# A change to a kernel

A Trainium2 kernel in raw Bass. Each change is traced through the code before it is run; then its result is given, and at the end why.

## The inputs

From the reference program:

~~~python
kernel_name = 'mk_perceiver_d2_seqx_r4_9baca3'
~~~

The reference program's inputs, by name, type and shape:

~~~text
x: float32 [1, 128, 256]
ctx_1024: float32 [1, 12544, 256]
mask_BxSxS2_bf1: bool [1, 128, 12544]
L0_xattn_Wq: float32 [256, 256]
L0_xattn_Wkv: float32 [256, 512]
L0_xattn_Wo: float32 [256, 256]
L0_attn_Wq: float32 [256, 768]
L0_attn_Wk: float32 [256, 768]
L0_attn_Wv: float32 [256, 1536]
L0_attn_Wg: float32 [256, 1536]
L0_attn_Wo: float32 [1536, 256]
L0_attn_conv_q: float32 [768, 4]
L0_attn_conv_k: float32 [768, 4]
L0_attn_conv_v: float32 [1536, 4]
L0_attn_Wgk: float32 [256, 12]
L0_attn_Wb: float32 [256, 12]
L0_attn_b_b: float32 [12]
L0_attn_A_log: float32 [12]
L0_attn_dt_bias: float32 [12]
L0_attn_g_norm_weight: float32 [128]
L0_ffn_router_w: float32 [8, 256]
L0_ffn_router_b: float32 [8]
L0_ffn_expert_w: float32 [8, 256, 256]
L0_ffn_expert_b: float32 [8, 256]
L1_xattn_Wq: float32 [256, 256]
L1_xattn_bq: float32 [256]
L1_xattn_Wk: float32 [256, 256]
L1_xattn_bk: float32 [256]
L1_xattn_Wv: float32 [256, 256]
L1_xattn_bv: float32 [256]
L1_attn_Wqkv: float32 [768, 256]
L1_attn_Wout: float32 [256, 256]
L1_attn_Wgate: float32 [256, 256]
L1_attn_bgate: float32 [256]
L1_attn_decay_param: float32 [16]
L1_ffn_Wg: float32 [256, 8]
L1_ffn_bg: float32 [8]
L1_ffn_We: float32 [8, 256, 256]
L1_ffn_be: float32 [8, 256]
~~~

## The kernel

This version passes the check below. Parts that the changes do not touch are left out, as marked.

~~~python
from contextlib import ExitStack
import concourse.bass as bass
from concourse import mybir
F32 = mybir.dt.float32
BF16 = mybir.dt.bfloat16
U8 = mybir.dt.uint8
ALU = mybir.AluOpType
ACT = mybir.ActivationFunctionType
AX = mybir.AxisListType
P = 128
D = 256
DC = D // P
M = 12544
CT = 7
CH = CT * P
HCH = CH // 2
NCH = M // CH
LN_EPS = 1e-5
MASKED = float(2.0 ** 100)
LOWEST = -float(2.0 ** 101)
H0, D0 = 4, 64
S0 = D0 ** -0.5
H1, D1 = 16, 16
S1 = D1 ** -0.5
K_TERM = (0, 1, 0, 1, 2, 0)
Q_TERM = (0, 0, 1, 1, 0, 2)
NJ = len(K_TERM)
KROWS = NJ * D1
KONES = KROWS + 3
NH, DK, DV = 12, 64, 128
KB = NH * DK // P
VB = NH * DV // P
CB = 2 * KB + VB
TAPS = 4
GH = 4
NG = NH // GH
LEVELS = (1, 2, 4, 8, 16, 32, 64)
E = 8
HL, DL = 16, 16
def build(nc, a, out):
    sems = {}
    counts = {}
    ctx = ExitStack()
    def S(name):
        if name not in sems:
            sems[name] = nc.alloc_semaphore(name)
        return sems[name]
    def renew(keep):
        old = [sems.pop(name) for name in list(sems) if name not in keep]
        counts.clear()
        nc.clear_and_free_semaphores(old)
        with nc.Block() as block:
            @block.gpsimd
            def _(pool):
                pool.nop()
    def some(value):
        return not (isinstance(value, int) and value <= 0)
    def nth(name):
        counts[name] = counts.get(name, 0) + 1
        return counts[name]
    def bc(ap, axis, shape):
        return ap.unsqueeze(axis).to_broadcast(shape)
    def wcols(w, c=DC):
        return w.rearrange("(c p) n -> p c n", c=c)
    def sb(st, name, shape, dt=F32):
        return st.enter_context(nc.sbuf_tensor(name, shape, dt))
    def maximum(dve, x, c, s, mx, top, run, dm, neg, n3, reads):
        dve.wait_ge(S("smread" + x), reads * (c + 1))
        dve.tensor_reduce(top[:], mx[:], AX.X, ALU.max).then_inc(S("maxstep" + x), 1)
        dve.wait_ge(S("maxstep" + x), 6 * c + 1)
        dve.tensor_tensor(run[:, s], run[:, 1 - s], top[:], ALU.max).then_inc(S("maxstep" + x), 1)
# ... lines 72 to 83 stand in the diff
        dve.tensor_copy(n3[:, 1], neg[:]).then_inc(S("maxstep" + x), 1)
        dve.wait_ge(S("maxstep" + x), 6 * c + 6)
        dve.tensor_tensor(n3[:, 2], neg[:], n3[:, 1], ALU.subtract).then_inc(S("n3" + x), 1)
    with ctx:
        bank = [ctx.enter_context(nc.psum_tensor(f"bank{i}", [P, 512], F32)) for i in range(8)]
        bankb = [b[:].bitcast(BF16) for b in bank]
        keep = ctx.enter_context(ExitStack())
        xres = sb(keep, "xres", [P, D])
        ident = sb(keep, "ident", [P, P])
        identb = sb(keep, "identb", [P, P], BF16)
        onesb = sb(keep, "onesb", [P, P], BF16)
        tri = sb(keep, "tri", [P, P])
        below = sb(keep, "below", [P, P])
        mhalf = sb(keep, "mhalf", [P, NH])
        eps6 = sb(keep, "eps6", [P, 1])
        stats = sb(keep, "stats", [P, 6])
        mv = sb(keep, "mv", [P, 2])
        rstd = sb(keep, "rstd", [P, 1])
        xn = sb(keep, "xn", [P, D])
        hT = sb(keep, "hT", [P, DC, P])
        def ln_dve(dve, tag):
            dve.bn_stats(stats[:], xres[:]).then_inc(S(tag + "_stats"), 1)
            dve.wait_ge(S(tag + "_stats"), nth(tag + "_stats"))
            dve.bn_aggr(mv[:], stats[:]).then_inc(S(tag + "_var"), 1)
            dve.wait_ge(S(tag + "_var"), nth(tag + "_var"))
            dve.wait_ge(S(tag + "_rstd"), 2)
            dve.tensor_scalar(xn[:], xres[:], mv[:, 0:1], rstd[:, 0:1], ALU.subtract, ALU.mult).then_inc(S(tag + "_xn"), 1)
            dve.wait_ge(S(tag + "_xn"), nth(tag + "_xn"))
        def ln_pool(pool, tag):
            pool.wait_ge(S(tag + "_var"), 1)
            pool.tensor_scalar(rstd[:], mv[:, 1:2], LN_EPS, None, ALU.add).then_inc(S(tag + "_rstd"), 1)
            pool.wait_ge(S(tag + "_rstd"), nth(tag + "_rstd"))
            pool.tensor_tensor(rstd[:], rstd[:], mhalf[:, 0:1], ALU.pow).then_inc(S(tag + "_rstd"), 1)
            pool.wait_ge(S(tag + "_rstd"), nth(tag + "_rstd"))
        def ln_pe(pe, tag, b):
            pe.wait_ge(S(tag + "_xn"), 1)
            for k in range(DC):
                ins = pe.transpose(bank[b][:, k * P:(k + 1) * P], xn[:, k * P:(k + 1) * P], ident[:])
            ins.then_inc(S(tag + "_xnT"), 1)
        def ln_act(act, tag, b):
            act.wait_ge(S(tag + "_xnT"), 1)
            act.copy(hT[:].rearrange("p k t -> p (k t)"), bank[b][:, 0:D]).then_inc(S(tag + "_hT"), 1)
        er = ExitStack()
        ew0 = sb(er, "ew0", [P, E * DC, D])
        gw = ExitStack()
        Wc = sb(gw, "Wc", [P, DC, CB * P])
        Wg = sb(gw, "Wg", [P, DC, NH * DV])
        Wo = sb(gw, "Wo", [P, NH, D])
        Wgb = sb(gw, "Wgb", [P, DC, 2 * NH])
        convw = sb(gw, "convw", [P, CB, TAPS])
        gbias = sb(gw, "gbias", [P, 2 * NH])
        nA = sb(gw, "nA", [P, NH])
        gnw = sb(gw, "gnw", [P, DV])
        def load_delta_weights(eng):
            def get(dst, src):
                eng.dma_start(dst, src).then_inc(S("gw_in"), 16)
            get(Wc[:, :, 0:KB * P], wcols(a["L0_attn_Wq"]))
            get(Wc[:, :, KB * P:2 * KB * P], wcols(a["L0_attn_Wk"]))
            get(Wc[:, :, 2 * KB * P:], wcols(a["L0_attn_Wv"]))
            get(Wg[:], wcols(a["L0_attn_Wg"]))
# ... lines 144 to 175 left out
        junk0 = sb(l0, "junk0", [P, 2, HCH])
# ... lines 177 to 190 left out
        with nc.Block() as block:
# ... lines 192 to 229 left out
            def _(dve):
# ... lines 231 to 235 left out
                for b in range(DC):
                    for e in range(2):
                        r = slice(e * D0, (e + 1) * D0)
                        dve.tensor_scalar(q0[r, b, e, :], bank[1][r, b * P:(b + 1) * P], S0, None,
# ... lines 240 to 257 left out
        PLAN0 = ((("T0",), ("T1",)), (("T2",), ("T3", "K0")), (("K1",), ("S0", "K2")), (("S1", "K3"), ("S2", "S3")),
                 (("S4", "V0"), ("S5",)), (("S6", "S7"), ("V1", "M0")), (("V2",), ("V3",)))
        ALL0 = tuple(op for before, after in PLAN0 for op in before + after)
        def steps(eng, step, last):
            step(0, 0, 0)
            with eng.Fori(0, (NCH - 2) // 2) as i:
                step(i * 2 + 1, 1, i)
                step(i * 2 + 2, 0, i + 1)
            last(NCH - 1, 1, (NCH - 2) // 2)
        with nc.Block() as block:
            @block.sync
            def _(sp):
# ... lines 270 to 287 left out
                with sp.Fori(0, (NCH - 4) // 2) as i:
                    step(i * 2 + 1, 1, i)
                    step(i * 2 + 2, 0, i + 1)
                step(NCH - 3, 1, None)
                rows(NCH - 1, 1)
            @block.tensor
            def _(pe):
                def side(op, c, s, n):
# ... lines 296 to 308 left out
                    elif op[0] == "K":
                        half, b = k // 2, k % 2
                        pe.wait_ge(S("ctxT0"), 4 * c + 2 * half + 2)
                        if some(8 * c + k - 1):
                            pe.wait_ge(S("kvread0"), 8 * c + k - 1)
                        for i in range(DC):
                            ins = pe.matmul(bank[KV[k % 2]][:, 0:HCH], Wkv0[:, i, b * P:(b + 1) * P],
                                            ctxT0[:, i, half * HCH:(half + 1) * HCH], start=(i == 0), stop=(i == DC - 1))
                        ins.then_inc(S("kv0"), 1)
                    elif op[0] == "S":
                        half, h = k // H0, k % H0
                        pe.wait_ge(S("kvread0"), 8 * c + 2 * half + h // 2 + 1)
# ... lines 321 to 324 left out
                        pe.matmul(bank[SM[k % 2]][:, 0:HCH], q0[:, h // 2, h % 2, :],
                                  kT0[:, s, h // 2, half * HCH:(half + 1) * HCH],
                                  start=True, stop=True).then_inc(S("sm0"), 1)
                    elif op[0] == "V":
# ... lines 329 to 341 left out
                def scores(c, s, n, t):
                    tile = slice(t * P, (t + 1) * P)
# ... lines 344 to 378 left out
                for op in ALL0:
                    side(op, 0, 0, 0)
                def step(c, s, n, ahead=True):
                    scores(c, s, n, 0)
                    if not (isinstance(c, int) and c == 0):
                        turn(c - 1)
                    for t in range(CT):
                        if t + 1 < CT:
                            scores(c, s, n, t + 1)
                        for op in PLAN0[t][0] if ahead else ():
                            side(op, c + 1, 1 - s, n + s)
                        values(c, s, t)
                        for op in PLAN0[t][1] if ahead else ():
                            side(op, c + 1, 1 - s, n + s)
                steps(pe, step, lambda c, s, n: step(c, s, n, False))
                turn(NCH - 1)
            @block.vector
            def _(dve):
                def side(op, c, s, n):
# ... lines 398 to 405 left out
                    elif op[0] == "S":
                        half, h = k // H0, k % H0
# ... lines 408 to 411 left out
                        dve.tensor_tensor_reduce(out=junk0[:, k % 2], in0=bank[SM[k % 2]][:, 0:HCH],
                                                 in1=pen0[:, s, half * HCH:(half + 1) * HCH], scale=1.0,
                                                 scalar=LOWEST, op0=ALU.add, op1=ALU.max,
                                                 accum_out=mx0[:, h, half:half + 1]).then_inc(S("smread0"), 1)
                    elif op[0] == "M":
# ... lines 417 to 432 left out
                for op in ALL0:
                    side(op, 0, 0, 0)
                def step(c, s, n):
                    for op in ALL0:
                        side(op, c + 1, 1 - s, n + s)
                        if op == "T1":
                            penalty(c + 1, 1 - s, n + s)
                        if op == "T2" and not (isinstance(c, int) and c == 0):
                            rescale(c - 1, 1 - s)
                steps(dve, step, lambda c, s, n: rescale(c - 1, 1 - s))
                rescale(NCH - 1, 1)
            @block.scalar
            def _(act):
                def side(op, c, s, n):
                    k = int(op[1:])
                    if op[0] == "K":
                        half, b = k // 2, k % 2
# ... lines 450 to 452 left out
                        act.copy(kT0[:, s, b, half * HCH:(half + 1) * HCH],
                                 bank[KV[k % 2]][:, 0:HCH]).then_inc(S("kvread0"), 1)
                    elif op[0] == "V":
# ... lines 456 to 462 left out
                    elif op[0] == "M":
# ... lines 464 to 479 left out
                for op in ALL0:
                    side(op, 0, 0, 0)
                def step(c, s, n, ahead=True):
                    if not (isinstance(c, int) and c == 0):
                        read_out(c - 1)
                    softmax(c, s, 0)
                    for t in range(CT):
                        if t + 1 < CT:
                            softmax(c, s, t + 1)
                        for op in PLAN0[t][0] + PLAN0[t][1] if ahead else ():
                            side(op, c + 1, 1 - s, n + s)
                steps(act, step, lambda c, s, n: step(c, s, n, False))
                read_out(NCH - 1)
# ... lines 493 to 497 left out
        half = sb(gd, "half", [P, 2])
# ... lines 499 to 506 left out
        R = sb(gd, "R", [P, 2, NH, P])
# ... lines 508 to 521 left out
        X, U = R[:, 0], R[:, 1]
        Z, dl = sq, rs
        def hb(g):
            return slice(g * GH, (g + 1) * GH)
        def b4(i):
            return bank[i][:].rearrange("p (h t) -> p h t", h=GH)
        with nc.Block() as block:
            @block.gpsimd
            def _(pool):
# ... lines 531 to 552 left out
                pool.memset(half[:], 0.0).then_inc(S("masks"), 1)
                pool.wait_ge(S("masks"), nth("masks"))
                for e in range(2):
                    r = slice(e * DK, (e + 1) * DK)
                    pool.memset(blk64[r, r], 1.0).then_inc(S("masks"), 1)
                    pool.wait_ge(S("masks"), nth("masks"))
                    pool.memset(half[r, e:e + 1], 1.0).then_inc(S("masks"), 1)
# ... lines 560 to 584 left out
            def _(dve):
# ... lines 586 to 638 left out
                for e in range(2):
                    dve.tensor_scalar(kv_[:, :, e], cv[:, KB:2 * KB], half[:, e:e + 1], None, ALU.mult).then_inc(S("kz"), 1)
# ... lines 641 to 649 left out
                for g in range(NG):
                    dve.wait_ge(S("A"), g + 1)
                    dve.tensor_tensor(X[:, hb(g)], A[:, hb(g)], bc(pair[:], 1, [P, GH, P]), ALU.mult).then_inc(S("XU"), 1)
                    dve.wait_ge(S("XU"), nth("XU"))
                    dve.tensor_tensor(X[:, hb(g)], bc(ident[:], 1, [P, GH, P]), X[:, hb(g)], ALU.subtract).then_inc(S("XU"), 1)
# ... lines 655 to 658 left out
                    dve.tensor_tensor(U[:, hb(g)], bc(ident[:], 1, [P, GH, P]), U[:, hb(g)], ALU.subtract).then_inc(S("XU"), 1)
# ... lines 660 to 669 left out
                for n in range(1, len(LEVELS) - 1):
                    for g in range(NG):
                        dve.wait_ge(S("XZ"), NG * (n - 1) + g + 1)
                        dve.tensor_tensor(X[:, hb(g)], X[:, hb(g)], b4(3 + g), ALU.subtract).then_inc(S("X"), 1)
                        dve.wait_ge(S("ZU"), NG * (n - 1) + g + 1)
                        dve.tensor_tensor(U[:, hb(g)], U[:, hb(g)], b4(g), ALU.subtract).then_inc(S("U"), 1)
                for g in range(NG):
                    dve.wait_ge(S("dmm"), g + 1)
                    dve.wait_ge(S("w"), g + 1)
                    dve.tensor_tensor(dl[:, hb(g)], w[:, hb(g)], b4(g), ALU.subtract).then_inc(S("dl"), 1)
# ... lines 680 to 684 left out
                dve.tensor_reduce(ss[:], at[:], AX.X, ALU.add).then_inc(S("ss"), 1)
# ... lines 686 to 751 left out
            def _(pe):
# ... lines 753 to 822 left out
                for n in range(1, len(LEVELS) - 1):
                    pe.wait_ge(S("Am"), n)
                    for g in range(NG):
                        pe.wait_ge(S("XU"), 4 * (g + 1))
                        if some(NG * (n - 2) + g + 1):
                            pe.wait_ge(S("X"), NG * (n - 2) + g + 1)
                        if some(NG * (n - 2) + g + 1):
                            pe.wait_ge(S("U"), NG * (n - 2) + g + 1)
                        heads(g, g, lambda h: Am[:, n % 2, h], lambda h: X[:, h], "Zmm")
# ... lines 832 to 837 left out
                for g in range(NG):
                    pe.wait_ge(S("U"), NG * (nl - 1) + g + 1)
                    pe.wait_ge(S("X"), NG * (nl - 1) + g + 1)
# ... lines 841 to 864 left out
        def experts(tag, ew, router, router_rows, router_bias, expert_bias, top, last):
# ... lines 866 to 890 left out
            with nc.Block() as block:
# ... lines 892 to 955 left out
                def _(dve):
# ... lines 957 to 961 left out
                    dve.tensor_reduce(best[:], lg[:], AX.X, ALU.max).then_inc(S(n("step")), 1)
                    dve.wait_ge(S(n("step")), nth(n("step")))
                    dve.tensor_scalar(lx[:], lg[:], best[:, 0:1], None, ALU.subtract).then_inc(S(n("shifted")), 1)
                    dve.wait_ge(S(n("shifted")), nth(n("shifted")))
                    dve.wait_ge(S(n("order")), E)
                    for r in range(top):
                        if r:
# ... lines 969 to 971 left out
                            dve.tensor_reduce(best[:], lg[:], AX.X, ALU.max).then_inc(S(n("step")), 1)
# ... lines 973 to 977 left out
                        dve.tensor_reduce(best[:], eq[:], AX.X, ALU.max).then_inc(S(n("step")), 1)
# ... lines 979 to 990 left out
                    dve.tensor_reduce(total[:], ex[:] if top == 1 else wt[:], AX.X, ALU.add).then_inc(S(n("step")), 1)
# ... lines 992 to 1013 left out
        acc1 = sb(xb, "acc1", [P, H1, D1 + 1])
        bv1 = sb(xb, "bv1", [P, D])
        rd1 = sb(xb, "rd1", [P, H1])
        o1 = sb(xb, "o1", [P, D])
        l1 = ExitStack()
        VW = H1 * (D1 + 1) + D1 - 1
        qrows = sb(l1, "qrows", [KONES, 2, H1, P], BF16)
        krows = sb(l1, "krows", [KONES, 2, H1, CH], BF16)
# ... lines 1022 to 1025 left out
        ctxT1 = sb(l1, "ctxT1", [P, 2, DC, CH])
        kf = sb(l1, "kf", [P, 2, HCH])
        kt3 = sb(l1, "kt3", [P, 3, DC, CH], BF16)
        mx1 = sb(l1, "mx1", [P, H1, 2])
        top1 = sb(l1, "top1", [P, H1])
        run1 = sb(l1, "run1", [P, 2, H1])
        dm1 = sb(l1, "dm1", [P, 2, H1])
        f1 = sb(l1, "f1", [P, 2, H1])
        HP = 32
        neg1 = sb(l1, "neg1", [P, H1])
# ... lines 1036 to 1045 left out
        with nc.Block() as block:
            @block.sync
            def _(sp):
# ... lines 1049 to 1053 left out
                sp.dma_start(bv1[:], a["L1_xattn_bv"].partition_broadcast(P)).then_inc(S("bv1_in"), 16)
                sp.dma_start(krows[KROWS:KONES].rearrange("p s h (r c) -> p (s h r) c", c=P),
                             onesb[KROWS:KONES].unsqueeze(1).to_broadcast([3, 2 * H1 * CT, P])
                             ).then_inc(S("krows_ones"), 16)
                sp.wait_ge(S("q3"), 3)
                sp.dma_start(qscr.rearrange("k (b p) q -> p (k b) q", b=DC),
                             q3[:].rearrange("p k b q -> p (k b) q")).then_inc(S("qscr"), 16)
                sp.wait_ge(S("qscr"), 16)
                for s in range(2):
                    for j in range(NJ):
                        sp.dma_start(qrows[j * D1:(j + 1) * D1, s],
                                     qscr[Q_TERM[j]].rearrange("(h d) q -> d h q", d=D1)).then_inc(S("qrows_in"), 16)
            @block.gpsimd
            def _(pool):
                ln_pool(pool, "ln2")
                v = v1[:].rearrange("p s t w -> p (s t) w")
                pool.memset(v[:, :, 0:H1 * (D1 + 1)].rearrange("p t (h d) -> p t h d", h=H1)[:, :, :, D1],
                            1.0).then_inc(S("v1_ones"), 1)
                pool.memset(v[:, :, H1 * (D1 + 1):], 0.0).then_inc(S("v1_ones"), 1)
                pool.memset(n31[:], 0.0).then_inc(S("n31_zero"), 1)
                pool.memset(acc1[:], 0.0).then_inc(S("acc1_zero"), 1)
                pool.memset(run1[:], LOWEST).then_inc(S("run1_lowest"), 1)
            @block.tensor
            def _(pe):
                ln_pe(pe, "ln2", 0)
                pe.wait_ge(S("raw1_in"), 48)
                for w_ in range(3):
                    for k in range(DC):
                        for c in range(DC):
                            ins = pe.transpose(bank[1 + w_][:, (k * DC + c) * P:(k * DC + c + 1) * P],
                                               raw1[:, w_, c, k * P:(k + 1) * P], ident[:])
                    ins.then_inc(S("WT1_psum"), 1)
                pe.wait_ge(S("WT1"), 1)
                pe.wait_ge(S("ln2_hT"), 1)
                for b in range(DC):
                    for k in range(DC):
                        ins = pe.matmul(bank[4][:, b * P:(b + 1) * P], WT1[:, 0, k, b * P:(b + 1) * P], hT[:, k, :],
                                        start=(k == 0), stop=(k == DC - 1))
                ins.then_inc(S("q1_psum"), 1)
            @block.scalar
            def _(act):
                ln_act(act, "ln2", 0)
                for w_ in range(3):
                    act.wait_ge(S("WT1_psum"), w_ + 1)
                    act.copy(WT1[:, w_].rearrange("p k o -> p (k o)"), bank[1 + w_][:]).then_inc(S("WT1"), 1)
            @block.vector
            def _(dve):
                ln_dve(dve, "ln2")
                dve.wait_ge(S("b1_in"), 32)
                dve.wait_ge(S("q1_psum"), 1)
                for b in range(DC):
                    dve.tensor_scalar(qf[:, b], bank[4][:, b * P:(b + 1) * P], b1[:, 0, b:b + 1], S1,
                                                ALU.add, ALU.mult).then_inc(S("qf"), 1)
                    dve.wait_ge(S("qf"), nth("qf"))
                dve.tensor_copy(q3[:, 0], qf[:]).then_inc(S("q3"), 1)
                dve.wait_ge(S("q3"), nth("q3"))
                dve.tensor_tensor(qf[:], qf[:], q3[:, 0], ALU.subtract).then_inc(S("qf"), 1)
                dve.wait_ge(S("qf"), nth("qf"))
                dve.tensor_copy(q3[:, 1], qf[:]).then_inc(S("q3"), 1)
                dve.wait_ge(S("q3"), nth("q3"))
# ... lines 1114 to 1129 stand in the diff
                step(i * 2 + 1, 1, i, True, True)
                step(i * 2 + 2, 0, i + 1, True, True)
            step(NCH - 3, 1, (NCH - 4) // 2, True, True)
            step(NCH - 2, 0, (NCH - 2) // 2, False, True)
            step(NCH - 1, 1, (NCH - 2) // 2, False, False)
        def sides(side, ops, c, s, n, two, one):
            for op in ops:
                if early(op):
                    if two:
                        side(op, c + 2, s, n + 1)
                elif one:
                    side(op, c + 1, 1 - s, n + s)
        with nc.Block() as block:
            @block.sync
            def _(sp):
                def load(c, s):
                    if some(4 * (c - 1)):
                        sp.wait_ge(S("xp1"), 4 * (c - 1))
                    sp.dma_start(ctx1[:, s], chunk_of(c)).then_inc(S(f"ctx1_{s}"), 16)
                def store(c, s, n):
                    sp.wait_ge(S("k31"), 4 * (c + 1))
                    sp.dma_start(kscr[s].rearrange("k (b p) m -> p (k b) m", b=DC),
                                 kt3[:].rearrange("p k b m -> p (k b) m")).then_inc(S(f"kscr_{s}"), 16)
                def gather(c, s, n):
                    used = UNITS * (c - 1)
                    stored = 16 * (n + 1)
                    if not isinstance(used, int):
                        used, stored = sp.snap(used), sp.snap(stored)
                    sp.wait_ge(S(f"kscr_{s}"), stored)
                    if some(used):
                        sp.wait_ge(S("st1"), used)
                    for j in range(NJ):
                        sp.dma_start(krows[j * D1:(j + 1) * D1, s],
                                     kscr[s, K_TERM[j]].rearrange("(h d) m -> d h m", d=D1)
                                     ).then_inc(S(f"krows_{s}"), 16)
                def rows(c, s):
                    sp.wait_ge(S("n3T1"), c + 1)
                    for k in range(3):
                        sp.dma_start(qrows[KROWS + k:KROWS + k + 1, s],
                                     n3T1[k * HP:k * HP + H1, s, :]).then_inc(S(f"mrow1_{s}"), 16)
                load(0, 0)
                load(1, 1)
                sp.dma_start(ew1[:], a["L1_ffn_We"].rearrange("e (c p) d -> p (e c) d", p=P)).then_inc(S("moe1ew_in"), 16)
                for k, name in enumerate(("L1_attn_Wqkv", "L1_attn_Wout", "L1_attn_Wgate")):
                    o = (0, 6, 8, 10)
                    sp.dma_start(lraw[:, o[k]:o[k + 1]], wcols(a[name], o[k + 1] - o[k])).then_inc(S("lraw_in"), 16)
                store(0, 0, 0)
                gather(0, 0, 0)
                load(2, 0)
                store(1, 1, 0)
                gather(1, 1, 0)
                rows(0, 0)
                def step(c, s, n, two, one):
                    if one and not (isinstance(c, int) and c == 0):
                        gather(c + 1, 1 - s, n + s)
                    if two and not (isinstance(c, int) and c == NCH - 3):
                        load(c + 3, 1 - s)
                    if two:
                        store(c + 2, s, n + 1)
                    if one:
                        rows(c + 1, 1 - s)
# ... lines 1191 to 1205 stand in the diff
                    k = int(op[1:])
                    if op[0] == "T":
                        if k == 0:
                            pe.wait_ge(S(f"ctx1_{s}"), 16 * n + 16)
                            if some(c - 1):
                                pe.wait_ge(S("n3T1"), c - 1)
                        if some(4 * c + k):
                            pe.wait_ge(S("ctxT1"), 4 * c + k)
                        h, t0, nt = TG[k]
                        for t in range(nt):
                            ins = pe.transpose(bank[XP1][:, t * P:(t + 1) * P], ctx1[:, s, t0 + t, h * P:(h + 1) * P],
# ... lines 1217 to 1230 stand in the diff
                                            start=(i == 0), stop=(i == DC - 1))
                        ins.then_inc(S("kmm1"), 1)
                    elif op[0] == "S":
# ... lines 1234 to 1251 stand in the diff
                                                ctxT1[:, s, i, (t0 + t) * P:(t0 + t + 1) * P], WT1[:, 2, i, :],
                                                start=(i == 0), stop=(i == DC - 1))
                        ins.then_inc(S("vmm1"), 1)
                    else:
                        pe.wait_ge(S("n31"), c + 1)
                        pe.wait_ge(S("ctxT1"), min(4 * (c + 2), 4 * NCH) if isinstance(c, int) else 4 * (c + 2))
                        pe.transpose(bankb[XP1][0:3 * HP, 0:P], n31[:].rearrange("p k h -> p (k h)"),
                                     identb[:]).then_inc(S("mt1"), 1)
                def scores(c, s, n, u):
                    t, j = u // 4, u % 4
                    if u == 0:
                        pe.wait_ge(S(f"mrow1_{s}"), 48 * n + 48)
                    if some(UNITS * c + u - 1):
                        pe.wait_ge(S("exp1"), UNITS * c + u - 1)
                    for i in range(GH):
                        h = GH * j + i
                        ins = pe.matmul(bank[ST1[u % 2]][:, i * P:(i + 1) * P], krows[:, s, h, t * P:(t + 1) * P],
                                        qrows[:, s, h, :], start=True, stop=True)
                    ins.then_inc(S("st1"), 1)
                def values(c, s, u):
                    t, j = u // 4, u % 4
                    pe.wait_ge(S("exp1"), UNITS * c + u + 1)
# ... lines 1274 to 1280 stand in the diff
                                        v1[:, s, t, h * (D1 + 1):h * (D1 + 1) + 32],
                                        p1[:, u % 4, i * P:(i + 1) * P],
                                        start=(u == 0), stop=(t == CT - 1), skip_group_check=True)
                    ins.then_inc(S("pv1"), 1)
                def turn(c):
                    pe.wait_ge(S("ots1"), c + 1)
                    if some(2 * c):
                        pe.wait_ge(S("acc1"), 2 * c)
                    for j in range(4):
                        ins = pe.transpose(bank[OB1][:, j * P:(j + 1) * P], ots1[:, j * P:(j + 1) * P], ident[:])
                    ins.then_inc(S("ob1"), 1)
                pe.wait_ge(S("qrows_in"), 16 * 2 * NJ)
                pe.wait_ge(S("krows_ones"), 16)
                for c in range(2):
                    for op in ALL1:
                        if early(op):
                            side(op, c, c, 0)
                for op in ALL1:
                    if not early(op):
                        side(op, 0, 0, 0)
                def step(c, s, n, two, one):
                    scores(c, s, n, 0)
                    if not (isinstance(c, int) and c == 0):
                        turn(c - 1)
# ... lines 1305 to 1330 stand in the diff
                def rescale(c, s):
                    dve.wait_ge(S("f1"), c + 1)
                    dve.tensor_tensor(acc1[:], acc1[:], bc(f1[:, s, :], 2, [P, H1, D1 + 1]), ALU.mult).then_inc(S("acc1"), 1)
                    dve.wait_ge(S("acc1"), 2 * c + 1)
                    dve.wait_ge(S("ob1"), c + 1)
                    dve.tensor_tensor(acc1[:], acc1[:],
                                      bank[OB1][:].rearrange("p (h d) -> p h d", h=H1)[:, :, 0:D1 + 1],
                                      ALU.add).then_inc(S("acc1"), 1)
                    dve.wait_ge(S("acc1"), 2 * c + 2)
                for c in range(2):
                    for op in ALL1:
                        if early(op):
                            side(op, c, c, 0)
                for op in ALL1:
                    if not early(op):
                        side(op, 0, 0, 0)
                def step(c, s, n, two, one):
                    if not (isinstance(c, int) and c == 0):
                        rescale(c - 1, 1 - s)
                    sides(side, ALL1, c, s, n, two, one)
                steps1(dve, step)
                rescale(NCH - 1, 1)
            @block.scalar
            def _(act):
                def side(op, c, s, n):
                    k = int(op[1:])
                    if op[0] == "T":
                        h, t0, nt = TG[k]
                        act.wait_ge(S("xp1"), 4 * c + k + 1)
                        if some(4 * (c - 1)):
# ... lines 1361 to 1367 stand in the diff
                            act.wait_ge(S("k31"), 4 * c + k - 1)
                        if some(16 * (n + s)):
                            act.wait_ge(S(f"kscr_{1 - s}"), 16 * (n + s))
                        act.activation(kf[:, k % 2, :], bank[KV1][:, 0:HCH], ACT.Identity, bias=b1[:, 1, b:b + 1])
                        act.activation(kt3[:, 0, b, cols], bank[KV1][:, 0:HCH], ACT.Identity,
                                       bias=b1[:, 1, b:b + 1]).then_inc(S("kread1"), 1)
                    elif op[0] == "V":
                        t0, nt = VG[k]
                        act.wait_ge(S("vmm1"), 4 * c + k + 1)
                        if some(UNITS * (c - 1)):
                            act.wait_ge(S("pv1"), UNITS * (c - 1))
                        act.copy(v1[:, s, t0:t0 + nt, 0:H1 * (D1 + 1)].rearrange("p t (h d) -> p t h d", h=H1)[:, :, :, 0:D1],
                                 bank[KV1][:, 0:nt * D].rearrange("p (t h d) -> p t h d", t=nt, h=H1)
                                 ).then_inc(S("vread1"), 1)
                    elif op[0] == "M":
                        act.wait_ge(S("mt1"), c + 1)
                        act.copy(n3T1[:, s, :], bankb[XP1][0:3 * HP, 0:P]).then_inc(S("n3T1"), 1)
                        act.wait_ge(S("dm1"), c + 1)
                        act.activation(f1[:, s, :], dm1[:, s, :], ACT.Exp).then_inc(S("f1"), 1)
                def softmax(c, s, u):
                    act.wait_ge(S("st1"), UNITS * c + u + 1)
                    if some(UNITS * c + u - 3):
                        act.wait_ge(S("pv1"), UNITS * c + u - 3)
                    act.activation(p1[:, u % 4, :], bank[ST1[u % 2]][:], ACT.Exp).then_inc(S("exp1"), 1)
                def read_out(c):
                    act.wait_ge(S("pv1"), UNITS * (c + 1))
                    if some(c):
                        act.wait_ge(S("ob1"), c)
                    act.copy(ots1[:], bank[OT1][:]).then_inc(S("ots1"), 1)
                for c in range(2):
                    for op in ALL1:
                        if early(op):
                            side(op, c, c, 0)
                for op in ALL1:
                    if not early(op):
                        side(op, 0, 0, 0)
                def step(c, s, n, two, one):
                    if not (isinstance(c, int) and c == 0):
                        read_out(c - 1)
                    softmax(c, s, 0)
# ... lines 1408 to 1414 stand in the diff
        la = ExitStack()
        lT = sb(la, "lT", [P, DC, 10, P])
        dec = sb(la, "dec", [P, DC])
        bg = sb(la, "bg", [P, DC])
        blk16 = sb(la, "blk16", [P, P])
        qkv = sb(la, "qkv", [P, 6, P])
        ng = sb(la, "ng", [P, 4, P])
        kvp = sb(la, "kvp", [P, DC, P])
        scan = sb(la, "scan", [P, 4, P])
        qs = sb(la, "qs", [P, DC, P])
        rden = sb(la, "rden", [P, DC, P])
        ol = sb(la, "ol", [P, DC, P])
        gl = sb(la, "gl", [P, DC, P])
        with nc.Block() as block:
            @block.sync
            def _(sp):
                dp = a["L1_attn_decay_param"].rearrange("(c h) -> c h", c=DC)
                for c in range(DC):
                    sp.dma_start(dec[:, c:c + 1], dp[c].unsqueeze(1).to_broadcast([HL // DC, DL]).unsqueeze(2)
                                 ).then_inc(S("dec_in"), 16)
                sp.dma_start(bg[:], a["L1_attn_bgate"].rearrange("(c p) -> p c", c=DC),
                             allow_slow_non_contiguous=True).then_inc(S("bg_in"), 16)
            @block.gpsimd
            def _(pool):
                pool.memset(blk16[:], 1.0).then_inc(S("blk16"), 1)
                pool.wait_ge(S("blk16"), nth("blk16"))
                v = blk16[:].rearrange("p (b u) -> p b u", u=DL)
                pool.affine_select(out=v, in_=v, compare_op=ALU.is_ge, fill=0.0, base=0,
                                              pattern=[[-DL, P // DL], [0, DL]], channel_multiplier=1).then_inc(S("blk16"), 1)
                pool.wait_ge(S("blk16"), nth("blk16"))
                pool.affine_select(out=v, in_=v, compare_op=ALU.is_ge, fill=0.0, base=DL - 1,
                                              pattern=[[DL, P // DL], [0, DL]], channel_multiplier=-1).then_inc(S("blk16"), 1)
                pool.wait_ge(S("blk16"), nth("blk16"))
                ln_pool(pool, "ln3")
            @block.vector
            def _(dve):
                dve.reciprocal(rd1[:], acc1[:, :, D1]).then_inc(S("lstep"), 1)
                dve.wait_ge(S("lstep"), nth("lstep"))
                o3 = o1[:].rearrange("p (h d) -> p h d", h=H1)
                dve.tensor_tensor(o3, acc1[:, :, 0:D1], bc(rd1[:], 2, [P, H1, D1]), ALU.mult).then_inc(S("lstep"), 1)
                dve.wait_ge(S("lstep"), nth("lstep"))
                dve.wait_ge(S("bv1_in"), 16)
                dve.tensor_tensor(o1[:], o1[:], bv1[:], ALU.add).then_inc(S("lstep"), 1)
                dve.wait_ge(S("lstep"), nth("lstep"))
                dve.tensor_tensor(xres[:], xres[:], o1[:], ALU.add).then_inc(S("lstep"), 1)
                dve.wait_ge(S("lstep"), nth("lstep"))
                ln_dve(dve, "ln3")
                dve.wait_ge(S("edec"), 1)
                dve.tensor_scalar(dec[:], dec[:], 1.0, None, ALU.add).then_inc(S("lstep"), 1)
                dve.wait_ge(S("lstep"), nth("lstep"))
                dve.reciprocal(dec[:], dec[:]).then_inc(S("lstep"), 1)
                dve.wait_ge(S("lstep"), nth("lstep"))
                dve.tensor_scalar(dec[:], dec[:], 1e-8, None, ALU.max).then_inc(S("lstep"), 1)
                dve.wait_ge(S("lstep"), nth("lstep"))
                dve.wait_ge(S("bg_in"), 16)
                dve.tensor_scalar(bg[:], bg[:], -1.0, None, ALU.mult).then_inc(S("nbg"), 1)
                dve.wait_ge(S("nbg"), nth("nbg"))
                dve.wait_ge(S("qkv"), 2)
                q4 = qkv[:, 0:4]
                dve.tensor_scalar(ng[:], q4, 0.0, None, ALU.min).then_inc(S("ng"), 1)
# ... lines 1475 to 1501 left out
                dve.tensor_tensor(kvp[:], ol[:], qkv[:, 4:6], ALU.subtract).then_inc(S("lstep"), 1)
# ... lines 1503 to 1594 left out
~~~

## The check

Each version is built for the chip and then run in the instruction-level simulator with its race detector on. The run must end, and the outputs must be finite and agree with the reference within bounds. A version can fail by a data race, a semaphore race, a deadlock, NaN or inf, wrong values, a read of memory that it has not written, or a refusal by the build. The simulator fills memory that was never written with NaN and refuses most reads of bytes that still belong to an earlier tile. The race detector takes semaphore waits and drains, with what follows from them, as order. Queue order serves between TensorE's matmuls and transposes, except in the row-tile case below; on another engine it does not order a compute instruction's write after an earlier compute instruction's read, whatever the distance. It also counts as data races, when nothing orders them, two engines on one PSUM bank and 32-partition quadrant, reads included; two matmuls from different row tiles of one tiling mode into one bank and quadrant; and two Pool instructions in which different Q7 cores both read or both write the same 16 partitions, the cores being counted from each operand's start partition. A wait on an engine's compute instruction covers its earlier compute instructions. Most reads of SBUF or PSUM bytes last written under another tensor's name are refused, padding included.

## Change 1, to the kernel above

~~~diff
--- before.py
+++ after.py
@@ -72,12 +72,11 @@
         dve.wait_ge(S("maxstep" + x), 6 * c + 2)
         if some(c - 1):
             dve.wait_ge(S("f" + x), c - 1)
-        dve.tensor_tensor(dm[:, s], run[:, 1 - s], run[:, s], ALU.subtract).then_inc(S("dm" + x), 1)
         dve.tensor_scalar(neg[:], run[:, s], -1.0, None, ALU.mult).then_inc(S("maxstep" + x), 1)
-        dve.wait_ge(S("maxstep" + x), 6 * c + 3)
         if some(c):
             dve.wait_ge(S("mt" + x), c)
-        dve.tensor_copy(n3[:, 0], neg[:]).then_inc(S("maxstep" + x), 1)
+        dve.tensor_scalar(n3[:, 0], run[:, s], -1.0, None, ALU.mult).then_inc(S("maxstep" + x), 1)
+        dve.tensor_tensor(dm[:, s], run[:, 1 - s], run[:, s], ALU.subtract).then_inc(S("dm" + x), 1)
         dve.wait_ge(S("maxstep" + x), 6 * c + 4)
         dve.tensor_tensor(neg[:], neg[:], n3[:, 0], ALU.subtract).then_inc(S("maxstep" + x), 1)
         dve.wait_ge(S("maxstep" + x), 6 * c + 5)
@@ -1114,16 +1113,18 @@
                 dve.tensor_tensor(q3[:, 2], qf[:], q3[:, 1], ALU.subtract).then_inc(S("q3"), 1)
                 dve.wait_ge(S("q3"), nth("q3"))
         raw.close()
-        XP1, KV1, SM1, ST1, OT1, OB1 = 0, 1, (2, 3), (4, 5), 6, 7
+        XP1, KV1, SM1, ST1, OT1, OB1 = 0, 1, (2, 3, 0), (4, 5), 6, 7
         UNITS = CT * H1 // GH
-        PLAN1 = {u: () for u in range(UNITS)}
-        PLAN1.update({0: ("T0", "T1"), 1: ("T2", "T3"), 2: ("K0",), 4: ("K1",), 5: ("K2",), 7: ("K3",),
-                      24: ("V0",), 25: ("V1",), 26: ("M0", "V2"), 27: ("V3",)})
-        for k in range(2 * H1):
-            PLAN1[8 + k // 2] += (f"S{k}",)
+        PLAN1 = (
+            (("T0",), ("V0",)), (("T1",), ()), (("T2",), ("V1",)), (("T3",), ()), (("S0",), ("S1",)),
+            (("S2", "K0", "S3"), ("S4",)), (("S5",), ("S6",)), (("S7",), ("S8",)), (("S9", "K1", "S10"), ("S11",)),
+            (("S12",), ("S13",)), (("S14",), ("S15",)), (("S16", "K2", "S17"), ("S18",)), (("S19",), ("S20",)),
+            (("S21",), ("S22",)), (("S23", "K3", "S24"), ("S25",)), (("S26",), ("S27",)), (("S28",), ("S29",)),
+            (("S30",), ("S31",)), ((), ()), ((), ()), ((), ()), (("V2",), ()), ((), ()), (("M0",), ()), (("V3",), ()),
+            ((), ()), ((), ()), ((), ()))
         def early(op):
             return op[0] in "TK"
-        ALL1 = tuple(op for u in range(UNITS) for op in PLAN1[u])
+        ALL1 = tuple(op for before, after in PLAN1 for op in before + after)
         def steps1(eng, step):
             step(0, 0, 0, True, True)
             with eng.Fori(0, (NCH - 4) // 2) as i:
@@ -1191,15 +1192,21 @@
                 steps1(sp, step)
             @block.gpsimd
             def _(pool):
-                def third(c):
+                def parts(c):
                     for k in range(4):
-                        b, half = k // 2, k % 2
+                        half, b = k // 2, k % 2
                         cols = slice(half * HCH, (half + 1) * HCH)
+                        pool.wait_ge(S("kread1"), 4 * c + k + 1)
+                        pool.tensor_tensor(kt3[:, 1, b, cols], kf[:, k % 2, :], kt3[:, 0, b, cols],
+                                           ALU.subtract).then_inc(S("k21"), 1)
                         pool.wait_ge(S("k21"), 4 * c + k + 1)
+                        pool.tensor_tensor(kf[:, k % 2, :], kf[:, k % 2, :], kt3[:, 0, b, cols],
+                                           ALU.subtract).then_inc(S("kr1"), 1)
+                        pool.wait_ge(S("kr1"), 4 * c + k + 1)
                         pool.tensor_tensor(kt3[:, 2, b, cols], kf[:, k % 2, :], kt3[:, 1, b, cols],
                                            ALU.subtract).then_inc(S("k31"), 1)
                 with pool.Fori(0, NCH) as c:
-                    third(c)
+                    parts(c)
             @block.tensor
             def _(pe):
                 def side(op, c, s, n):
@@ -1217,14 +1224,12 @@
                                                ident[:])
                         ins.then_inc(S("xp1"), 1)
                     elif op[0] == "K":
-                        b, half = k // 2, k % 2
-                        pe.wait_ge(S("ctxT1"), 4 * c + 4)
-                        if k == 0:
-                            if some(4 * (c - 1)):
-                                pe.wait_ge(S("vread1"), 4 * (c - 1))
-                        else:
-                            if some(4 * c + k):
-                                pe.wait_ge(S("kread1"), 4 * c + k)
+                        half, b = k // 2, k % 2
+                        pe.wait_ge(S("ctxT1"), 4 * c + 2 * half + 2)
+                        if k == 0 and not (isinstance(c, int) and c < 2):
+                            pe.wait_ge(S("vread1"), 4 * (c - 1) + 2)
+                        elif some(4 * c + k):
+                            pe.wait_ge(S("kread1"), 4 * c + k)
                         for i in range(DC):
                             ins = pe.matmul(bank[KV1][:, 0:HCH], WT1[:, 1, i, b * P:(b + 1) * P],
                                             ctxT1[:, s, i, half * HCH:(half + 1) * HCH],
@@ -1234,18 +1239,19 @@
                         h, half = k // 2, k % 2
                         if k == 0:
                             pe.wait_ge(S(f"krows_{s}"), 16 * NJ * (n + 1))
-                        if some(2 * H1 * c + k - 1):
-                            pe.wait_ge(S("smread1"), 2 * H1 * c + k - 1)
-                        pe.matmul(bank[SM1[k % 2]][:, 0:HCH], qrows[0:KROWS, s, h, :],
+                        if k == 2:
+                            pe.wait_ge(S("ctxT1"), min(4 * (c + 2), 4 * NCH) if isinstance(c, int) else 4 * (c + 2))
+                        elif some(2 * H1 * c + max(k - 2, 0)):
+                            pe.wait_ge(S("smread1"), 2 * H1 * c + max(k - 2, 0))
+                        pe.matmul(bank[SM1[k % 3]][:, 0:HCH], qrows[0:KROWS, s, h, :],
                                   krows[0:KROWS, s, h, half * HCH:(half + 1) * HCH],
                                   start=True, stop=True).then_inc(S("sm1"), 1)
                     elif op[0] == "V":
                         t0, nt = VG[k]
-                        if k == 0:
+                        if k == 2 or isinstance(c, int) and c == 0:
                             pe.wait_ge(S("kread1"), min(4 * (c + 2), 4 * NCH) if isinstance(c, int) else 4 * (c + 2))
-                        else:
-                            if some(4 * c + k):
-                                pe.wait_ge(S("vread1"), 4 * c + k)
+                        if some(4 * c + k):
+                            pe.wait_ge(S("vread1"), 4 * c + k)
                         for t in range(nt):
                             for i in range(DC):
                                 ins = pe.matmul(bank[KV1][:, t * D:(t + 1) * D],
@@ -1274,7 +1280,8 @@
                     if u == 0:
                         if some(c):
                             pe.wait_ge(S("ots1"), c)
-                        pe.wait_ge(S("vread1"), 4 * c + 4)
+                    if u % 8 == 0:
+                        pe.wait_ge(S("vread1"), 4 * c + u // 8 + 1)
                     for i in range(GH):
                         h = GH * j + i
                         ins = pe.matmul(bank[OT1][32 * i:32 * i + 32, j * P:(j + 1) * P],
@@ -1305,26 +1312,19 @@
                     for u in range(UNITS):
                         if u + 1 < UNITS:
                             scores(c, s, n, u + 1)
-                        sides(side, PLAN1[u], c, s, n, two, one)
+                        sides(side, PLAN1[u][0], c, s, n, two, one)
                         values(c, s, u)
+                        sides(side, PLAN1[u][1], c, s, n, two, one)
                 steps1(pe, step)
                 turn(NCH - 1)
             @block.vector
             def _(dve):
                 def side(op, c, s, n):
                     k = int(op[1:])
-                    if op[0] == "K":
-                        b, half = k // 2, k % 2
-                        cols = slice(half * HCH, (half + 1) * HCH)
-                        dve.wait_ge(S("kread1"), 4 * c + k + 1)
-                        dve.tensor_tensor(kf[:, k % 2, :], kf[:, k % 2, :], kt3[:, 0, b, cols],
-                                          ALU.subtract).then_inc(S("kr1"), 1)
-                        dve.wait_ge(S("kr1"), 4 * c + k + 1)
-                        dve.tensor_copy(kt3[:, 1, b, cols], kf[:, k % 2, :]).then_inc(S("k21"), 1)
-                    elif op[0] == "S":
+                    if op[0] == "S":
                         h, half = k // 2, k % 2
                         dve.wait_ge(S("sm1"), 2 * H1 * c + k + 1)
-                        dve.tensor_reduce(mx1[:, h, half:half + 1], bank[SM1[k % 2]][:, 0:HCH], AX.X,
+                        dve.tensor_reduce(mx1[:, h, half:half + 1], bank[SM1[k % 3]][:, 0:HCH], AX.X,
                                           ALU.max).then_inc(S("smread1"), 1)
                     elif op[0] == "M":
                         maximum(dve, "1", c, s, mx1, top1, run1, dm1, neg1, n31[:, :, 0:H1], 2 * H1)
@@ -1361,7 +1361,7 @@
                             act.wait_ge(S("vmm1"), 4 * (c - 1))
                         act.copy(ctxT1[:, s, h, t0 * P:(t0 + nt) * P], bank[XP1][:, 0:nt * P]).then_inc(S("ctxT1"), 1)
                     elif op[0] == "K":
-                        b, half = k // 2, k % 2
+                        half, b = k // 2, k % 2
                         cols = slice(half * HCH, (half + 1) * HCH)
                         act.wait_ge(S("kmm1"), 4 * c + k + 1)
                         if some(4 * c + k - 1):
@@ -1408,7 +1408,7 @@
                     for u in range(UNITS):
                         if u + 1 < UNITS:
                             softmax(c, s, u + 1)
-                        sides(side, PLAN1[u], c, s, n, two, one)
+                        sides(side, PLAN1[u][0] + PLAN1[u][1], c, s, n, two, one)
                 steps1(act, step)
                 read_out(NCH - 1)
         l1.close()
~~~

### Trace

1. Hunks in order.
 - `maximum` (levels 0 and 1): drops the `maxstep` wait for 6c+3, forms `n3[:, 0]` from `run`, and moves `dm` later.
 - Constants: `SM1` becomes (2, 3, 0), so bank 0 is shared with `XP1`. `PLAN1` becomes before/after pairs.
 - Pool: `third` becomes `parts`, which takes over the DVE's K work on `kf`, `kt3`, `k21`, `kr1` and `k31`.
 - PE K: half/b order swapped, new `ctxT1`, `vread1` and `kread1` waits on bank 1.
 - PE S: k%3 banks, new waits. PE V: new waits.
 - `values`: `vread1` wait in quarters. PE step: sides split around `values`.
 - DVE: K branch removed, S reads k%3. ACT: half/b swapped, plan concatenated.

2. `maximum`: do the counts still agree? `maxstep` increments are top 1, run 2, neg 3, n3[0] 4, neg 5, n3[1] 6, so still six per call. Both `neg` and `n3[:, 0]` read `run[:, s]` after the wait for 6c+2. The subtraction `neg - n3[:, 0]` waits for 6c+4, which covers both writers. `n3[:, 0]` is the same rounding of -run.

3. `dm` moved: `dm` at c reads `run[:, 1 - s]`, which call c+1 overwrites. It precedes the increment to 6c+5 in queue order, and that value is waited for, which covers it. Its own overwrite is guarded by the remaining `f` wait of c-1. The wait `mt` ≥ c now precedes `dm`, but `mt` c needs only the previous chunk's `n3`, so no cycle arises. ACT's level-1 M needs `dm1` c+1 after `mt1` c+1, and DVE issues `dm` before `n3`.

4. `PLAN1` length: 5 entries end at S0, four more make 9, four make 13, four make 17, S30 through V3 make 25, three empty make 28 = `UNITS`. S0 to S31, T0–T3, K0–K3, V0–V3 and M0 each occur once.

5. Bank 0, S after T. In step c, T is chunk c+2 (u = 0 to 3) and S is chunk C = c+1. S2 (u = 5) waits `ctxT1` ≥ 4(C+2) = 4(c+3), which is T3 of chunk c+2 copied out. In the prologue it is 8, meaning chunks 0 and 1. In step 10 it is 52, chunks to 12. In step 12, C = 13, min gives 56, reached in step 11. The count is always attainable.

6. S reuse: S5 waits `smread1` ≥ 32C+3, so S2 has been read. S3 waits 32C+1, so S0 has been read. S0 and S1 wait 32C, which covers every read of the previous chunk, including S29 on bank 0 and S31 on bank 3. S2 itself has no `smread1` wait, but S0 already made it on the same queue. For C = 0 there is no earlier read.

7. Bank 0, M and T after S: PE's M waits `n31` ≥ C+1; DVE's `maximum` first waits `smread1` 32(C+1), so all S reads are over. T0 of chunk c+2 waits `n3T1` ≥ c+1, which is ACT's copy of M for chunk c. Thus DVE and ACT reads never meet there while T runs.

8. What of step 12, where no T runs? S2 of chunk 13 writes bank 0 after ACT read M of chunk 12 in step 11, and `ctxT1` ≥ 56 was already met before that M. Does anything order the read? `scores(12, ...)` at u = 0 waits `mrow1_0`, and `rows` issued that DMA only after `n3T1` ≥ 13. PE passes that wait before S2, so the ACT copy is over.

9. Bank 1. V0 and V1 of chunk C = c+1 come first, then K0–K3 of chunk c+2, then V2 and V3.
 - V0 waits `vread1` 4C, V1 4C+1.
 - K0 for chunk q = c+2 waits 4(q-1)+2, exactly V1 of chunk c+1 (step 0: q = 2, 6). K1–K3 wait `kread1` 4q+k.
 - V2 waits `kread1` 4(C+2), K3 of chunk c+2, and `vread1` 4C+2. V3 waits 4C+3.
 - Prologue: K0 of chunk 1 takes the elif, `kread1` ≥ 4; V0 of chunk 0 waits 8.
 - Step 12: min caps at 56.

10. K inputs: `ctxT1` ≥ 4c+2·half+2 depends on `TG`, whose lines are left out. Is half 0 complete at 2? In the prologue T3's own wait already gives 4c+3, so the first three groups are present. Each group is at most 4 tiles (one bank, 512 fp32). With four groups covering two channel blocks of seven tiles, both plausible orders have tiles 0–3 of both blocks within three. In the steps K0 follows S2, which waited for all four. Half 1 waits 4c+4.

11. half/b swap: PE weights use b and columns use half; ACT uses bias b and the same cols; Pool uses the same k mapping. All three agree.

12. Pool `parts`: kt3[1] = bf16(kf − kt3[0]); then kf −= kt3[0] after `k21`; then kt3[2] = kf − kt3[1] after `kr1`. These are the same three terms. `kread1` sits on ACT's second activation, so its wait covers the `kf` activation too. ACT overwrites `kf[:, k % 2]` after `k31` ≥ 4c+k−1: for c = 1, k = 0, that is 3, k = 2 of chunk 0 done. All operands are in SBUF and start at partition 0, so the Q7 cores keep to their own partitions and the Trainium skill's warning about consecutive Pool instructions is met by the self-waits too.

13. `kt3` overwritten during a store? ACT waits `kscr_{1-s}` ≥ 16(n+s), the previous chunk's store, before writing kt3[0]; Pool's writes follow `kread1`, so they inherit it. `store` waits `k31` 4(c+1), covering all three parts. The removed DVE K block took only `kread1`/`kr1` waits; `k21`, `kr1` and `k31` now have a single incrementer, Pool.

14. DRAM `kscr[s]`: `store(c + 2)` overwrites what gather c read. S0 of chunk c in step c−1 waited `krows_s`, and K0 of chunk c+2 follows on PE, then ACT, Pool, store. Ordered.

15. `values`: u = 0, 8, 16, 24 wait 4c+1 to 4c+4. `VG` is left out; with at most two tiles of 256 columns per bank and four groups for seven tiles, the natural split is 2, 2, 2, 1, matching t = u//4. In any case V3 of chunk c came a step earlier: in step c−1 PE's V2 needs `vread1` 4c+2, so a count of 4c+4 is met only by V3. With 2,2,2,1 each u reads copied tiles, so this closes on that split.

16. Earlier V0: ACT's copy into `v1` waits `pv1` 28(C−1) = 28c, all values of chunk c−1, complete in step c−1. T's copy into `ctxT1[:, s]` waits `vmm1` 4(c+1), all V of chunk c.

17. Deadlock: PE at u runs scores u+1, before, values u, after; ACT runs softmax u+1, before, after. `values` u needs `exp1` from softmax u, issued earlier on ACT. ACT's V0 copy waits for PE's V0, which waits only on softmax 0 through `values`. DVE needs `ob1` from `turn`, issued before any S. ACT's K0 wait on the earlier store depends on Pool and SP only. SP's gather of c+1 waits `st1` 28c, met in step c−1. No cycle.

18. Weighing. No fault was found. The riskiest new access is S on bank 0 against ACT's M copy in step 12, closed by the `mrow1` wait in `scores`. Remaining doubt lies in the unseen `TG`, `VG` and the registers needed by new wait values. The forecast is a pass.

Verdict before the run: it passes the check (chance of passing: 88 in 100).

### Result

The version passed the check.

## Why change 1 passed

A near version deadlocked:

~~~text
DeadlockException: Deadlock detected!
simulate(): machine quiescent with 27 timeline(s) still parked — deadlock:
  core 0 I-3084: parked on SemWait { wait: SyncWait { sync_type: semaphore, id: 156, ant_name: Some("n3T1"), wait_mode: sem_ge_imm, wait_value: Some(1), wait_reg: None }, receive_overhead_ns: 0 }
  core 0 I-3210: parked on SemWait { wait: SyncWait { sync_type: semaphore, id: 160, ant_name: Some("kread1"), wait_mode: sem_ge_reg, wait_value: None, wait_reg: Some("Pool_tmp_3207") }, receive_overhead_ns: 35 }
[cut]
~~~

From that version to this one (the hunks that bear on the fault; 4 others are left out):

~~~diff
--- before.py
+++ after.py
@@ -1115,13 +1114,13 @@
                 dve.wait_ge(S("q3"), nth("q3"))
         raw.close()
-        XP1, KV1, SM1, ST1, OT1, OB1 = 0, 1, (2, 3), (4, 5), 6, 7
+        XP1, KV1, SM1, ST1, OT1, OB1 = 0, 1, (2, 3, 0), (4, 5), 6, 7
         UNITS = CT * H1 // GH
         PLAN1 = (
-            (("V0",), ()), (("T0",), ()), (("V1",), ()), (("T1",), ("S0",)), (("S1",), ()),
-            (("S2", "K0", "S3"), ("S4",)), (("T2",), ("S5",)), (("S6",), ()), (("S7", "K1", "S8"), ("S9",)),
-            (("T3",), ("S10",)), (("S11",), ()), (("S12",), ("S13",)), (("K2", "S14"), ("S15",)), ((), ("S16",)),
-            (("S17",), ()), (("S18", "K3", "S19"), ("S20",)), ((), ("S21",)), (("S22",), ()), (("S23",), ()),
-            (("S24", "V2", "S25"), ("S26",)), ((), ("S27",)), (("S28",), ()), (("S29",), ()), (("S30",), ()),
-            (("M0",), ("S31",)), ((), ()), (("V3",), ()), ((), ()),)
+            (("T0",), ("V0",)), (("T1",), ()), (("T2",), ("V1",)), (("T3",), ()), (("S0",), ("S1",)),
+            (("S2", "K0", "S3"), ("S4",)), (("S5",), ("S6",)), (("S7",), ("S8",)), (("S9", "K1", "S10"), ("S11",)),
+            (("S12",), ("S13",)), (("S14",), ("S15",)), (("S16", "K2", "S17"), ("S18",)), (("S19",), ("S20",)),
+            (("S21",), ("S22",)), (("S23", "K3", "S24"), ("S25",)), (("S26",), ("S27",)), (("S28",), ("S29",)),
+            (("S30",), ("S31",)), ((), ()), ((), ()), ((), ()), (("V2",), ()), ((), ()), (("M0",), ()), (("V3",), ()),
+            ((), ()), ((), ()), ((), ()))
         def early(op):
             return op[0] in "TK"
~~~

`maximum` opens with `dve.wait_ge(S("smread" + x), reads * (c + 1))`, called with `reads` = `2 * H1` = 32. `smread1` is raised only by DVE's own S reductions, 32 per chunk, and DVE runs `ALL1` in plan order. The rule, from the code: `M0` must stand after all of S0 to S31 in `PLAN1`, or DVE waits for an increment behind itself on its own queue.

This version keeps that with `(("S30",), ("S31",))` in entry 17 and `(("M0",), ())` in entry 23.

The near version has `(("M0",), ("S31",))`. In the prologue DVE has issued S0 to S30, so `smread1` stops at 31 while `maximum` waits for 32. PE orders its M before S31 too, and waits on `n31`. So `n31` never rises, PE gives no `mt1`, and ACT gives no `n3T1`. The message's park on `n3T1` at `wait_value: Some(1)` is likely SP's `rows(0, 0)`; no engine is printed for it. Pool's `kread1` park is likely a chunk that ACT, stuck at its M, never reaches. DVE's own wait lies in the cut part, so the link is read from the code.

The third score bank is held by `ctxT1` ≥ 4(c+2) before S2, and by `smread1` up to k−2.

On a chip. No chip run of this version is shown, and a pass in the simulator leaves that open.

The trace in hindsight. No step compared `M0` with S31 on DVE's queue. Step 4 checked only the number of entries and that each operation occurs once; step 7 used "`maximum` first waits `smread1` 32(C+1)" for bank 0 without asking whether DVE could reach 32; step 17 closed the deadlock without it. Steps 5 to 8 do close the bank 0 sharing.

Step 17, "PE's V0, which waits only on softmax 0": false; V0 also waits `vread1` ≥ 4C. Step 17, "depends on Pool and SP only": false; Pool's `k31` needs ACT's `kread1`, and SP's queue places stores behind `rows`, which waits for ACT's `n3T1`. Step 3, "`mt` c needs only the previous chunk's `n3`": false at level 1; PE's M also waits for `ctxT1`. Step 1 counts `k31` in the DVE's K work: false; Pool's `third` already raised it.

Steps 10 and 15 rested on the left-out `TG` and `VG`; the pass settles their splits for the simulator, and the register doubt for the build.

To carry over. When a plan that orders the operations of in-order queues is rewritten, check that each operation waiting for a full count, as `M0` does on `smread1`, comes after every operation of its own queue that raises that count.
